# Summing the sixteen state products of the selective scan on the tensor engine through transpose-mode matmuls, with a copy and a transpose back

A Trainium2 kernel in raw Bass, reviewed for correctness before it was run.

## The reference

~~~python
import numpy as np
import jax
import jax.numpy as jnp
def _softmax(x, axis=-1):
    return jax.nn.softmax(x, axis=axis)
def _gelu(x):
    return jax.nn.gelu(x, approximate=True)
def _silu(x):
    return jax.nn.silu(x)
def _sigmoid(x):
    return jax.nn.sigmoid(x)
def _layernorm(x, axis=-1, eps=1e-5):
    m = jnp.mean(x, axis=axis, keepdims=True)
    v = jnp.var(x, axis=axis, keepdims=True)
    return (x - m) / jnp.sqrt(v + eps)
def _scatter_add(tgt, idx, src, axis=0):
    return tgt.at[idx].add(src)
def _segment_sum(src, seg, n):
    return jax.ops.segment_sum(src, seg, n)
kernel_name = 'mk_conv_preact_d2_conv_nchw512_d53f94'
def setup_inputs(seed: int = 0):
    np.random.seed(seed)
    _w = jnp.asarray
    def _rec_inputs():
        import jax
        import jax.numpy as jnp
        _gk = jax.random.key(seed)
        x = -0.0002928 + 1 * jax.random.normal(jax.random.fold_in(_gk, 1), (2, 512, 64, 64), jnp.float32)
        return x
    x = _rec_inputs()
    def _L0_conv_setup():
        import jax, jax.numpy as jnp
        import numpy as np
        DIM = 512
        D_STATE = 16
        D_CONV = 4
        D_INNER = 1024
        DT_RANK = 32
        EPS = 1e-05
        def _selective_scan(u, delta, A, Bm, Cm, D_skip):
            def step(h, inp):
                u_t, d_t, b_t, c_t = inp
                dA = jnp.exp(d_t[..., None] * A)
                dBu = (d_t * u_t)[..., None] * b_t[:, None, :]
                h = dA * h + dBu
                y = jnp.einsum('bdn,bn->bd', h, c_t)
                return (h, y)
            B, L, d = u.shape
            h0 = jnp.zeros((B, d, A.shape[1]), u.dtype)
            xs = (u.transpose(1, 0, 2), delta.transpose(1, 0, 2), Bm.transpose(1, 0, 2), Cm.transpose(1, 0, 2))
            _, ys = jax.lax.scan(step, h0, xs)
            y = ys.transpose(1, 0, 2)
            return y + u * D_skip
        def _mamba_layer(x, ln_w, ln_b, in_proj_w, conv_w, conv_b, x_proj_w, dt_proj_w, dt_proj_b, A_log, D_skip, out_proj_w):
            B, C = x.shape[:2]
            img_dims = x.shape[2:]
            xf = x.reshape(B, C, -1).transpose(0, 2, 1)
            mu = jnp.mean(xf, -1, keepdims=True)
            var = jnp.mean(jnp.square(xf - mu), -1, keepdims=True)
            xn = (xf - mu) * jax.lax.rsqrt(var + EPS) * ln_w + ln_b
            xz = xn @ in_proj_w.T
            xin, z = jnp.split(xz, 2, axis=-1)
            xc = xin.transpose(0, 2, 1)
            w = conv_w[:, None, :]
            xc = jax.lax.conv_general_dilated(xc, w, window_strides=(1,), padding=[(D_CONV - 1, 0)], feature_group_count=D_INNER, dimension_numbers=('NCH', 'OIH', 'NCH'))
            xc = jax.nn.silu(xc + conv_b[None, :, None])
            xs = xc.transpose(0, 2, 1)
            x_dbl = xs @ x_proj_w.T
            dt = x_dbl[..., :DT_RANK]
            Bm = x_dbl[..., DT_RANK:DT_RANK + D_STATE]
            Cm = x_dbl[..., DT_RANK + D_STATE:]
            delta = jax.nn.softplus(dt @ dt_proj_w.T + dt_proj_b)
            A = -jnp.exp(A_log)
            y = _selective_scan(xs, delta, A, Bm, Cm, D_skip)
            y = y * jax.nn.silu(z)
            out = y @ out_proj_w.T
            return out.transpose(0, 2, 1).reshape(B, C, *img_dims)
        key = jax.random.key(seed)
        ks = jax.random.split(key, 8)
        s = 0.02
        x = jax.random.normal(ks[0], (2, DIM, 64, 64), jnp.float32)
        in_proj_w = jax.random.normal(ks[1], (2 * D_INNER, DIM), jnp.float32) * s
        conv_w = jax.random.normal(ks[2], (D_INNER, D_CONV), jnp.float32) * 0.25
        conv_b = jnp.zeros((D_INNER,), jnp.float32)
        x_proj_w = jax.random.normal(ks[3], (DT_RANK + 2 * D_STATE, D_INNER), jnp.float32) * s
        dt_proj_w = jax.random.normal(ks[4], (D_INNER, DT_RANK), jnp.float32) * DT_RANK ** (-0.5)
        dt_proj_b = jnp.full((D_INNER,), -4.0, jnp.float32)
        A_log = jnp.log(jnp.broadcast_to(jnp.arange(1, D_STATE + 1, dtype=jnp.float32), (D_INNER, D_STATE)))
        D_skip = jnp.ones((D_INNER,), jnp.float32)
        out_proj_w = jax.random.normal(ks[5], (DIM, D_INNER), jnp.float32) * s
        ln_w = jnp.ones((DIM,), jnp.float32)
        ln_b = jnp.zeros((DIM,), jnp.float32)
        return {'x': x, 'ln_w': ln_w, 'ln_b': ln_b, 'in_proj_w': in_proj_w, 'conv_w': conv_w, 'conv_b': conv_b, 'x_proj_w': x_proj_w, 'dt_proj_w': dt_proj_w, 'dt_proj_b': dt_proj_b, 'A_log': A_log, 'D_skip': D_skip, 'out_proj_w': out_proj_w}
    _L0_conv_all = _L0_conv_setup()
    _L0_conv_in = {k: v for k, v in _L0_conv_all.items() if k in ('ln_w', 'ln_b', 'in_proj_w', 'conv_w', 'conv_b', 'x_proj_w', 'dt_proj_w', 'dt_proj_b', 'A_log', 'D_skip', 'out_proj_w', )}
    del _L0_conv_all
    def _L1_conv_setup():
        import jax, jax.numpy as jnp
        import numpy as np
        DIM = 512
        HEADS = 8
        DIM_HEAD = 64
        HIDDEN = HEADS * DIM_HEAD
        B, H, W = (16, 64, 64)
        key = jax.random.key(seed)
        k1, k2, k3, k4 = jax.random.split(key, 4)
        x = jax.random.normal(k1, (B, DIM, H, W), dtype=jnp.float32)
        w_qkv = jax.random.normal(k2, (3 * HIDDEN, DIM), dtype=jnp.float32) * (1.0 / np.sqrt(DIM))
        w_out = jax.random.normal(k3, (DIM, HIDDEN), dtype=jnp.float32) * (1.0 / np.sqrt(HIDDEN))
        b_out = jax.random.normal(k4, (DIM,), dtype=jnp.float32) * 0.01
        return {'x': x, 'w_qkv': w_qkv, 'w_out': w_out, 'b_out': b_out}
    _L1_conv_all = _L1_conv_setup()
    _L1_conv_in = {k: v for k, v in _L1_conv_all.items() if k in ('w_qkv', 'w_out', 'b_out', )}
    del _L1_conv_all
    return {
        "x": x,
        "L0_conv_ln_w": _L0_conv_in["ln_w"],
        "L0_conv_ln_b": _L0_conv_in["ln_b"],
        "L0_conv_in_proj_w": _L0_conv_in["in_proj_w"],
        "L0_conv_conv_w": _L0_conv_in["conv_w"],
        "L0_conv_conv_b": _L0_conv_in["conv_b"],
        "L0_conv_x_proj_w": _L0_conv_in["x_proj_w"],
        "L0_conv_dt_proj_w": _L0_conv_in["dt_proj_w"],
        "L0_conv_dt_proj_b": _L0_conv_in["dt_proj_b"],
        "L0_conv_A_log": _L0_conv_in["A_log"],
        "L0_conv_D_skip": _L0_conv_in["D_skip"],
        "L0_conv_out_proj_w": _L0_conv_in["out_proj_w"],
        "L1_conv_w_qkv": _L1_conv_in["w_qkv"],
        "L1_conv_w_out": _L1_conv_in["w_out"],
        "L1_conv_b_out": _L1_conv_in["b_out"],
    }
def reference(x, L0_conv_ln_w, L0_conv_ln_b, L0_conv_in_proj_w, L0_conv_conv_w, L0_conv_conv_b, L0_conv_x_proj_w, L0_conv_dt_proj_w, L0_conv_dt_proj_b, L0_conv_A_log, L0_conv_D_skip, L0_conv_out_proj_w, L1_conv_w_qkv, L1_conv_w_out, L1_conv_b_out):
    import jax
    import jax.numpy as jnp
    def _L0_conv_ref(x, ln_w, ln_b, in_proj_w, conv_w, conv_b, x_proj_w, dt_proj_w, dt_proj_b, A_log, D_skip, out_proj_w):
        import jax, jax.numpy as jnp
        import numpy as np
        DIM = 512
        D_STATE = 16
        D_CONV = 4
        D_INNER = 1024
        DT_RANK = 32
        EPS = 1e-05
        def _selective_scan(u, delta, A, Bm, Cm, D_skip):
            def step(h, inp):
                u_t, d_t, b_t, c_t = inp
                dA = jnp.exp(d_t[..., None] * A)
                dBu = (d_t * u_t)[..., None] * b_t[:, None, :]
                h = dA * h + dBu
                y = jnp.einsum('bdn,bn->bd', h, c_t)
                return (h, y)
            B, L, d = u.shape
            h0 = jnp.zeros((B, d, A.shape[1]), u.dtype)
            xs = (u.transpose(1, 0, 2), delta.transpose(1, 0, 2), Bm.transpose(1, 0, 2), Cm.transpose(1, 0, 2))
            _, ys = jax.lax.scan(step, h0, xs)
            y = ys.transpose(1, 0, 2)
            return y + u * D_skip
        def _mamba_layer(x, ln_w, ln_b, in_proj_w, conv_w, conv_b, x_proj_w, dt_proj_w, dt_proj_b, A_log, D_skip, out_proj_w):
            B, C = x.shape[:2]
            img_dims = x.shape[2:]
            xf = x.reshape(B, C, -1).transpose(0, 2, 1)
            mu = jnp.mean(xf, -1, keepdims=True)
            var = jnp.mean(jnp.square(xf - mu), -1, keepdims=True)
            xn = (xf - mu) * jax.lax.rsqrt(var + EPS) * ln_w + ln_b
            xz = xn @ in_proj_w.T
            xin, z = jnp.split(xz, 2, axis=-1)
            xc = xin.transpose(0, 2, 1)
            w = conv_w[:, None, :]
            xc = jax.lax.conv_general_dilated(xc, w, window_strides=(1,), padding=[(D_CONV - 1, 0)], feature_group_count=D_INNER, dimension_numbers=('NCH', 'OIH', 'NCH'))
            xc = jax.nn.silu(xc + conv_b[None, :, None])
            xs = xc.transpose(0, 2, 1)
            x_dbl = xs @ x_proj_w.T
            dt = x_dbl[..., :DT_RANK]
            Bm = x_dbl[..., DT_RANK:DT_RANK + D_STATE]
            Cm = x_dbl[..., DT_RANK + D_STATE:]
            delta = jax.nn.softplus(dt @ dt_proj_w.T + dt_proj_b)
            A = -jnp.exp(A_log)
            y = _selective_scan(xs, delta, A, Bm, Cm, D_skip)
            y = y * jax.nn.silu(z)
            out = y @ out_proj_w.T
            return out.transpose(0, 2, 1).reshape(B, C, *img_dims)
        return _mamba_layer(x, ln_w, ln_b, in_proj_w, conv_w, conv_b, x_proj_w, dt_proj_w, dt_proj_b, A_log, D_skip, out_proj_w)
    def _L1_conv_ref(x, w_qkv, w_out, b_out):
        import jax, jax.numpy as jnp
        import numpy as np
        DIM = 512
        HEADS = 8
        DIM_HEAD = 64
        HIDDEN = HEADS * DIM_HEAD
        B, H, W = (16, 64, 64)
        b, c, h, w = x.shape
        l = h * w
        xf = x.reshape(b, c, l)
        qkv = jnp.einsum('oc,bcl->bol', w_qkv, xf)
        q, k, v = jnp.split(qkv, 3, axis=1)
        q = q.reshape(b, HEADS, DIM_HEAD, l)
        k = jax.nn.softmax(k.reshape(b, HEADS, DIM_HEAD, l), axis=-1)
        v = v.reshape(b, HEADS, DIM_HEAD, l)
        context = jnp.einsum('bhdl,bhel->bhde', k, v)
        out = jnp.einsum('bhde,bhdl->bhel', context, q)
        out = out.reshape(b, HIDDEN, l)
        y = jnp.einsum('oc,bcl->bol', w_out, out) + b_out[None, :, None]
        return y.reshape(b, c, h, w)
    def _gn(v, G=32, eps=1e-5):
        B_, C_, H_, W_ = v.shape
        g = v.reshape(B_, G, C_ // G, H_, W_)
        m = jnp.mean(g, axis=(2, 3, 4), keepdims=True)
        s = jnp.var(g, axis=(2, 3, 4), keepdims=True)
        return ((g - m) / jnp.sqrt(s + eps)).reshape(v.shape)
    def _ln_c(v, eps=1e-6):
        m = jnp.mean(v, axis=1, keepdims=True)
        s = jnp.var(v, axis=1, keepdims=True)
        return (v - m) / jnp.sqrt(s + eps)
    def _ln_t(v, eps=1e-5):
        m = jnp.mean(v, axis=-1, keepdims=True)
        s = jnp.var(v, axis=-1, keepdims=True)
        return (v - m) / jnp.sqrt(s + eps)
    def _to_tokens(v):
        B_, C_, H_, W_ = v.shape
        return v.reshape(B_, C_, H_ * W_).transpose(0, 2, 1)
    def _from_tokens(t, like):
        B_, C_, H_, W_ = like.shape
        return t.transpose(0, 2, 1).reshape(B_, C_, H_, W_)
    x = x + _L0_conv_ref(_gn(x), L0_conv_ln_w, L0_conv_ln_b, L0_conv_in_proj_w, L0_conv_conv_w, L0_conv_conv_b, L0_conv_x_proj_w, L0_conv_dt_proj_w, L0_conv_dt_proj_b, L0_conv_A_log, L0_conv_D_skip, L0_conv_out_proj_w)
    x = x + _L1_conv_ref(_gn(x), L1_conv_w_qkv, L1_conv_w_out, L1_conv_b_out)
    return x
_drawn_inputs = setup_inputs
def setup_inputs(seed=0):
    import zlib
    import numpy as np
    out = dict(_drawn_inputs(seed))
    spreads = {'L0_conv_ln_w': (1.0, 0.6),
     'L0_conv_ln_b': (0.0, 0.8),
     'L0_conv_conv_b': (0.0, 0.458),
     'L0_conv_dt_proj_b': (-4.0, 0.6),
     'L0_conv_D_skip': (1.0, 0.6)}
    factors = {'L0_conv_x_proj_w': 8.0,
     'L0_conv_dt_proj_w': 8.0,
     'L0_conv_A_log': 8.0,
     'L1_conv_b_out': 52.056}
    for name, (base, spread) in spreads.items():
        noise = np.random.default_rng([zlib.crc32(name.encode()), seed]).standard_normal(out[name].shape)
        drawn = base * np.exp(spread * noise) if base else spread * noise
        out[name] = jnp.asarray(drawn.astype(out[name].dtype))
    for name, factor in factors.items():
        out[name] = (out[name] * factor).astype(out[name].dtype)
    return out
~~~

## The kernel before

This version passed the check below.

Parts that the change does not touch are left out, as marked.

~~~python
import concourse.bass as bass
from concourse import mybir
from concourse.alu_op_type import AluOpType
from contextlib import ExitStack
FP32 = mybir.dt.float32
FP32R = mybir.dt.float32r
ALU = mybir.AluOpType
ACT = mybir.ActivationFunctionType
AX = mybir.AxisListType
P = 128
BATCH, DIM, TOKENS = 2, 512, 4096
CT = DIM // P
T = 512
CB = TOKENS // T
CHUNKS = BATCH * CB
INNER, STATE, TAPS, RANK = 1024, 16, 4, 32
JT = INNER // P
STEPS = JT * STATE
GROUP = DIM // 32
LN_EPS = 1e-5
GN_EPS = 1e-5
H_RING, HC_RING, DA_RING = 8, 4, 3
SUM_LAG = 2
NORM, MEAN, CENTER = (4, 5, 9, 10), (6, 7, 10, 11), 15
SQUARE, VARIANCE = (17, 20), (17, 18, 20, 21)
RSTD, NEWTON, SCALE, AFFINE = 24, 26, 27, 29
OUT_MM = (tuple(range(6, 14)), (17, *range(20, 27)), tuple(range(27, 35)), (33, *range(36, 43)))
OUT_ADD = (17, 30, 39, 47)
IN_MM = tuple(42 + 8 * t for t in range(JT))
TAP3, CONV, TANH, SILU = 6, 8, 10, 12
X_MM, DBL, DT_SPLIT = (107, 108, 109, 111), 113, 114
DT_MM, SP_ABS, SP_EXP, SP_ROUND, SP_LN, SP_REST, SP_SUM, SP_DELTA = 14, 1, 3, 4, 6, 7, 9, 10
DT_MM7, SP_ABS7, SP_EXP7, SP_ROUND7, SP_LN7, SP_REST7, SP_SUM7, SP_DELTA7 = 3, 6, 7, 8, 9, 10, 11, 12
Z_MM, Z_TANH, Z_SILU = (2, 2, 2, 3), 8, 11
Y_SKIP, Y_GATE = 3, 5
def wait(engine, sem, value):
    if isinstance(value, int) and value <= 0:
        return
    engine.wait_ge(sem, value)
def group_coefficients(nc, ctx, block, name, stats, tiles, per_tile, averages, psum, scale, bias):
    mv = ctx.enter_context(nc.sbuf_tensor(f"{name}_mean_var", [P, tiles, 2], FP32))
    gm = ctx.enter_context(nc.sbuf_tensor(f"{name}_group_mean", [P, tiles], FP32))
    dev = ctx.enter_context(nc.sbuf_tensor(f"{name}_spread", [P, tiles], FP32))
    gv = ctx.enter_context(nc.sbuf_tensor(f"{name}_group_var", [P, tiles], FP32))
    tmp = ctx.enter_context(nc.sbuf_tensor(f"{name}_tmp", [P, tiles], FP32))
    v_step = ctx.enter_context(nc.semaphore(f"{name}_v_step"))
    mean_mm = ctx.enter_context(nc.semaphore(f"{name}_mean_mm"))
    var_mm = ctx.enter_context(nc.semaphore(f"{name}_var_mm"))
    a_step = ctx.enter_context(nc.semaphore(f"{name}_a_step"))
    mean_ps, var_ps = psum[:, 0:tiles], psum[:, 64:64 + tiles]
    def vector(dve, done):
        count = [0]
        def step(instruction):
            count[0] += 1
            instruction.then_inc(v_step, 1)
            dve.wait_ge(v_step, count[0])
        for i in range(tiles):
            last = dve.bn_aggr(mv[:, i, :], stats(i))
            if i < tiles - 1:
# ... lines 60 to 75 left out
    def tensor(pe):
        pe.wait_ge(v_step, tiles)
        pe.matmul(mean_ps, averages, mv[:, :, 0], start=True, stop=True).then_inc(mean_mm, 1)
        pe.wait_ge(v_step, tiles + 4)
        pe.matmul(var_ps, averages, dev[:, :], start=True, stop=True).then_inc(var_mm, 1)
    def scalar(act):
        act.wait_ge(v_step, tiles + 5)
# ... lines 83 to 86 left out
def mamba_and_linear_attention(nc, x, ln_w, ln_b, in_proj, conv_w, conv_b, x_proj, dt_proj, dt_b, a_log, d_skip,
                               out_proj, qkv, q_rows, w_out1, b_out1, out):
    x_v = x.rearrange("b (ct p) (cb t) -> b cb p ct t", p=P, t=T)
    x2_d = nc.dram_tensor("x2", [BATCH, DIM, TOKENS], FP32).ap()
    x2_v = x2_d.rearrange("b (ct p) (cb t) -> b cb ct p t", p=P, t=T)
    x_tile_v = x.rearrange("b (ct p) (cb t) -> b cb ct p t", p=P, t=T)
    bc_d = nc.dram_tensor("b_and_c_rows", [2 * STATE, T], FP32).ap()
    outer = ExitStack()
    with outer:
        def sb(name, shape, stack=outer, dtype=FP32):
            return stack.enter_context(nc.sbuf_tensor(name, shape, dtype))
        def sem(name):
            return outer.enter_context(nc.semaphore(name))
        identity = sb("identity", [P, P])
        averages = sb("averages", [P, P])
        x2_stats = sb("x2_stats", [P, CT, CHUNKS, 6])
        layer0 = ExitStack()
        with layer0:
# ... lines 105 to 113 left out
            b_ln = sb("b_ln", [P, CT], layer0)
            neg_a = sb("neg_a", [P, JT, STATE], layer0)
            channel_mean = sb("channel_mean", [P, P], layer0)
            eps = sb("eps", [P, 1], layer0)
# ... lines 118 to 140 left out
            banks = [layer0.enter_context(nc.psum_tensor(f"bank{i}", [P, T], FP32)) for i in range(8)]
# ... lines 142 to 156 left out
            with ExitStack() as setup:
# ... lines 158 to 183 left out
                def _(pool):
                    pool.memset(identity[:, :], 1.0).then_inc(consts, 1)
                    pool.memset(averages[:, :], 1.0 / GROUP).then_inc(consts, 1)
                    pool.memset(channel_mean[:, :], 1.0 / DIM).then_inc(consts, 1)
# ... lines 188 to 252 left out
            tanh_x = sem("tanh_x")
            xs_ready = sem("xs_ready")
            x_mm = sem("x_mm")
            dt_split = sem("dt_split")
            dbl_ready = sem("dbl_ready")
            bc_stored = sem("bc_stored")
            bc_loaded = [sem(f"bc_loaded{n}") for n in range(STATE)]
            dt_mm = sem("dt_mm")
            dt_read = sem("dt_read")
            sp_exp = sem("sp_exp")
            sp_step = sem("sp_step")
            sp_rest = sem("sp_rest")
            sp_ln = sem("sp_ln")
            sp_sum = sem("sp_sum")
            delta_ready = sem("delta_ready")
            z_mm = sem("z_mm")
            tanh_z = sem("tanh_z")
            zs_ready = sem("zs_ready")
            du_ready = sem("du_ready")
            da_ready = sem("da_ready")
            dbu_ready = sem("dbu_ready")
            h_ready = sem("h_ready")
            hc_ready = sem("hc_ready")
            n_summed = sem("n_summed")
            y_skip = sem("y_skip")
            gated = sem("gated")
            out_mm = sem("out_mm")
            res_loaded = [sem(f"res_loaded{i}") for i in range(2)]
            x2_ready = sem("x2_ready")
            x2_stat = sem("x2_stat")
            x2_stored = [sem(f"x2_stored{i}") for i in range(2)]
            def settle(engine, fence):
                engine.sem_inc(fence, 1)
            def chunk_loop(body):
                def on(engine):
                    body(engine, -1, False, True, False)
                    body(engine, 0, True, True, False)
                    with engine.Fori(1, CHUNKS - 1) as c:
                        body(engine, c, True, True, True)
                    body(engine, CHUNKS - 1, True, False, True)
                    body(engine, CHUNKS, False, False, True)
                return on
            with ExitStack() as main:
                block = main.enter_context(nc.Block())
                def sync_chunk(sp, c, scan, front, project):
                    f = c + 1
                    if project:
                        o = c - 1
                        for ct in range(CT + 2):
# ... lines 302 to 312 left out
                    if front:
                        wait(sp, dbu_ready, STEPS * c + STATE + 1)
                        settle(sp, sp_fence)
                        sp.wait_ge(dbl_ready, f + 1)
                        sp.dma_start(bc_d, bc_rows).then_inc(bc_stored, 16)
                        sp.wait_ge(bc_stored, 16 * (f + 1))
                        settle(sp, sp_fence)
                        for n in range(STATE):
                            wait(sp, dbu_ready, STEPS * c + (JT - 1) * STATE + n + 1)
                            wait(sp, hc_ready, STEPS * c + (JT - 1) * STATE + n + 1)
                            for k in range(2):
                                row = STATE * k + n
                                sp.dma_start(bc[:, k, n, :],
                                             bc_d[row:row + 1, :].partition_broadcast(P)).then_inc(bc_loaded[n], 16)
                def scalar_chunk(act, c, scan, front, project):
                    f = c + 1
                    for j in range(JT):
                        for n in range(STATE):
                            tile, slot = JT * c + j, STATE * j + n
                            step = STEPS * c + slot
                            if front and slot == 0:
# ... lines 334 to 369 left out
                            for t in range(JT) if front else ():
                                if slot == IN_MM[t] + TAP3:
                                    act.wait_ge(in_mm, JT * f + t + 1)
                                    wait(act, conv_step, (TAPS - 1) * (JT * f + t))
                                    act.activation(raw[:, TAPS - 1:], in_ps[t % 2][:, :], ACT.Copy)
                                    act.activation(raw[:, 0:TAPS - 1], halo[:, t, :], ACT.Copy).then_inc(raw_ready, 1)
                                    act.wait_ge(raw_ready, JT * f + t + 1)
                                    act.activation(halo[:, t, :], in_ps[t % 2][:, T - 3:T], ACT.Copy,
                                                   scale=keep_now[:, 1:2]).then_inc(halo_saved, 1)
                                    act.wait_ge(halo_saved, JT * f + t + 1)
# ... lines 380 to 387 left out
                            if front and slot == DBL:
                                act.wait_ge(x_mm, f + 1)
                                wait(act, dt_mm, JT * f)
                                wait(act, bc_stored, 16 * f)
                                act.activation(bc_rows, pa[3 * RANK:, :], ACT.Copy)
                                act.activation(dt_rows[:, :], pa[0:3 * RANK, :], ACT.Copy).then_inc(dbl_ready, 1)
                            if front if j == 7 else scan:
                                nt = tile + 1
                                dt_ps = pout if j == 7 else pb
                                jn = (j + 1) % JT
                                if n == (SP_ABS7 if j == 7 else SP_ABS):
                                    act.wait_ge(dt_mm, nt + 1)
                                    wait(act, delta_ready, nt)
                                    act.activation(sp_e[:, :], dt_ps[:, :], ACT.Abs,
                                                   bias=b_dt[:, jn:jn + 1]).then_inc(sp_exp, 1)
                                    act.activation(sp_m[:, :], dt_ps[:, :], ACT.Relu,
                                                   bias=b_dt[:, jn:jn + 1]).then_inc(dt_read, 1)
                                if n == (SP_EXP7 if j == 7 else SP_EXP):
                                    act.wait_ge(sp_exp, 2 * nt + 1)
                                    act.activation(sp_e[:, :], sp_e[:, :], ACT.Exp, scale=-1.0).then_inc(sp_exp, 1)
                                    act.wait_ge(sp_exp, 2 * nt + 2)
                                    act.activation(sp_w[:, :], sp_e[:, :], ACT.Identity,
                                                   bias=one[:, 0:1]).then_inc(sp_step, 1)
                                if n == (SP_ROUND7 if j == 7 else SP_ROUND):
                                    act.wait_ge(sp_step, 2 * nt + 1)
                                    act.activation(sp_w[:, :], sp_w[:, :], ACT.Identity,
                                                   bias=minus_one[:, 0:1]).then_inc(sp_step, 1)
                                if n == (SP_LN7 if j == 7 else SP_LN):
                                    act.activation(sp_l[:, :], sp_e[:, :], ACT.Ln, bias=one[:, 0:1]).then_inc(sp_ln, 1)
                            if scan and n == Z_TANH:
                                act.wait_ge(z_mm, tile + 1)
                                wait(act, gated, tile)
                                act.activation(zs[:, :], pb[:, :], ACT.Tanh).then_inc(tanh_z, 1)
                            if scan and n > 0 or (j > 0 and scan):
                                prev = step - 1
                                col = STATE * j + n - 1
                                act.wait_ge(h_ready, prev + 1)
                                act.activation(carry[:, col:col + 1], hs[:, (n - 1) % H_RING, T - 1:T], ACT.Copy,
                                               scale=keep_now[:, 0:1]).then_inc(carried, 1)
                            if scan and j == 0 and n == 0 and not (isinstance(c, int) and c == 0):
                                act.wait_ge(h_ready, step)
                                act.activation(carry[:, STEPS - 1:STEPS], hs[:, H_RING - 1, T - 1:T], ACT.Copy,
                                               scale=keep_now[:, 0:1]).then_inc(carried, 1)
                            if (scan or front) and j == 0 and n == 0:
                                wait(act, carried, STEPS * c)
                                wait(act, halo_saved, JT * f)
                                act.activation(keep_now[:, :], keep[:, bass.ds(c + 1, 2)], ACT.Copy).then_inc(keep_set, 1)
                                act.wait_ge(keep_set, c + 2)
                            target = slot + 2
                            if scan if target < STEPS else front:
                                jn, nn = target // STATE % JT, target % STATE
                                if nn == 0:
                                    act.wait_ge(delta_ready, tile + 2)
                                wait(act, h_ready, step + (target % STEPS < DA_RING - 1))
                                act.activation(da_ps[target % STEPS % DA_RING][:, :], delta[:, jn % 2, :], ACT.Exp,
                                               scale=neg_a[:, jn, nn:nn + 1]).then_inc(da_ready, 1)
                def vector_chunk(dve, c, scan, front, project):
                    f = c + 1
                    for j in range(JT):
                        for n in range(STATE):
                            tile, slot = JT * c + j, STATE * j + n
                            step = STEPS * c + slot
                            if front and slot == CENTER:
# ... lines 451 to 472 left out
                                    dve.wait_ge(tap3, JT * f + t + 1)
                                    k = (TAPS - 1) * (JT * f + t)
                                    for s in range(1, TAPS):
                                        wait(dve, conv_step, k + s - 1)
                                        w = w_conv[:, t, TAPS - 1 - s:TAPS - s]
                                        dve.scalar_tensor_tensor(in_ps[t % 2][:, :], raw[:, TAPS - 1 - s:TAPS - 1 - s + T], w,
                                                                 in_ps[t % 2][:, :], ALU.mult,
                                                                 ALU.add).then_inc(conv_step, 1)
                                if slot == IN_MM[t] + SILU:
                                    dve.wait_ge(tanh_x, JT * f + t + 1)
                                    half = xs[:, f % 2, t, :]
                                    dve.scalar_tensor_tensor(half, half, 1.0, in_ps[t % 2][:, :], ALU.add,
                                                             ALU.mult).then_inc(xs_ready, 1)
                            if front and slot == DT_SPLIT:
                                dve.wait_ge(dbl_ready, f + 1)
                                mid = slice(RANK, 2 * RANK)
                                dve.tensor_tensor(dt_rows[mid, :], pa[mid, :], dt_rows[mid, :],
                                                  ALU.subtract).then_inc(dt_split, 1)
                            if scan and n == Z_SILU:
                                dve.wait_ge(tanh_z, tile + 1)
                                dve.scalar_tensor_tensor(zs[:, :], zs[:, :], 1.0, pb[:, :], ALU.add,
                                                         ALU.mult).then_inc(zs_ready, 1)
                            if n == Y_SKIP and ((scan and j > 0) or (project and j == 0)):
                                jp, o = (j - 1) % JT, (c if j > 0 else c - 1)
                                dve.wait_ge(n_summed, STATE * tile)
                                dve.scalar_tensor_tensor(xs[:, o % 2, jp, :], xs[:, o % 2, jp, :], skip[:, jp:jp + 1],
                                                         y_ps[:, :], ALU.mult, ALU.add).then_inc(y_skip, 1)
                            if project and slot in OUT_ADD:
                                ct = OUT_ADD.index(slot)
                                o = c - 1
                                dve.wait_ge(out_mm, CT * o + ct + 1)
                                dve.wait_ge(res_loaded[ct % 2], 16 * (2 * o + ct // 2 + 1))
                                dve.tensor_tensor(xres[:, ct % 2, :], out_ps[ct][:, :], xres[:, ct % 2, :],
                                                  ALU.add).then_inc(x2_ready, 1)
                                dve.wait_ge(x2_ready, CT * o + ct + 1)
                                dve.bn_stats(x2_stats[:, ct, bass.ds(o, 1), :].rearrange("p a s -> p (a s)"),
                                             xres[:, ct % 2, :]).then_inc(x2_stat, 1)
                            last = j == JT - 1 and n == STATE - 1
                            if (scan and not last) or (last and front):
                                nn, jn = (n + 1) % STATE, (j + (n + 1) // STATE) % JT
                                cn = c + 1 if last else c
                                if nn == 0:
                                    wait(dve, dbu_ready, step + 1)
                                    dve.wait_ge(delta_ready, tile + 2)
                                    wait(dve, xs_ready, JT * cn + jn + 1)
                                    dve.tensor_tensor(du_ps[:, :], delta[:, jn % 2, :], xs[:, cn % 2, jn, :],
                                                      ALU.mult).then_inc(du_ready, 1)
                                    dve.wait_ge(du_ready, tile + 2)
                                if jn == 0:
                                    dve.wait_ge(bc_loaded[nn], 32 * (cn + 1))
                                wait(dve, hc_ready, step + 2 - H_RING)
                                wait(dve, carried, step + 2 - H_RING)
                                dve.tensor_tensor(hs[:, nn % H_RING, :], du_ps[:, :], bc[:, 0, nn, :],
                                                  ALU.mult).then_inc(dbu_ready, 1)
                            if scan:
                                dve.wait_ge(da_ready, step + 1)
                                dve.wait_ge(dbu_ready, step + 1)
                                dve.tensor_tensor_scan(hs[:, n % H_RING, :], da_ps[slot % DA_RING][:, :],
                                                       hs[:, n % H_RING, :],
                                                       carry[:, STATE * j + n:STATE * j + n + 1], ALU.mult,
                                                       ALU.add).then_inc(h_ready, 1)
                def gpsimd_chunk(pool, c, scan, front, project):
                    for j in range(JT):
                        for n in range(STATE):
                            tile, slot = JT * c + j, STATE * j + n
                            step = STEPS * c + slot
                            if (front if j == 7 else scan) and n == (SP_REST7 if j == 7 else SP_REST):
                                pool.wait_ge(sp_step, 2 * tile + 4)
                                pool.tensor_tensor(sp_w[:, :], sp_w[:, :], sp_e[:, :], ALU.subtract).then_inc(sp_rest, 1)
                            nt = tile + 1
                            if (front if j == 7 else scan) and n == (SP_SUM7 if j == 7 else SP_SUM):
                                pool.wait_ge(sp_ln, nt + 1)
                                pool.tensor_tensor(sp_m[:, :], sp_m[:, :], sp_l[:, :], ALU.add).then_inc(sp_sum, 1)
                            if (front if j == 7 else scan) and n == (SP_DELTA7 if j == 7 else SP_DELTA):
                                pool.wait_ge(sp_sum, nt + 1)
                                pool.wait_ge(sp_rest, nt + 1)
                                wait(pool, da_ready, STATE * (nt - 1))
                                wait(pool, du_ready, nt - 1)
                                pool.tensor_tensor(delta[:, (j + 1) % 2, :], sp_m[:, :], sp_w[:, :],
                                                   ALU.subtract).then_inc(delta_ready, 1)
                            if n == Y_GATE and ((scan and j > 0) or (project and j == 0)):
                                jp, o = (j - 1) % JT, (c if j > 0 else c - 1)
                                pool.wait_ge(y_skip, tile)
                                pool.wait_ge(zs_ready, tile)
                                pool.tensor_tensor(xs[:, o % 2, jp, :], xs[:, o % 2, jp, :], zs[:, :],
                                                   ALU.mult).then_inc(gated, 1)
                            if scan:
                                pool.wait_ge(h_ready, step + 1)
                                wait(pool, n_summed, step + 1 - HC_RING)
                                pool.tensor_tensor(hc[:, n % HC_RING, :], hs[:, n % H_RING, :], bc[:, 1, n, :],
                                                   ALU.mult).then_inc(hc_ready, 1)
                def tensor_chunk(pe, c, scan, front, project):
                    f = c + 1
                    for j in range(JT):
                        for n in range(STATE):
                            tile, slot = JT * c + j, STATE * j + n
                            step = STEPS * c + slot
                            if front and slot in MEAN:
                                ct = MEAN.index(slot)
                                pe.wait_ge(gn_applied, CT * f + ct + 1)
                                if ct == 0:
                                    wait(pe, dt_split, f)
                                mm = pe.matmul(pa[:, :], channel_mean[:, :], xn[:, f % 2, ct, :], start=ct == 0,
                                               stop=ct == CT - 1)
                                if ct == CT - 1:
                                    mm.then_inc(mean_mm, 1)
                            if front and slot in VARIANCE:
                                ct = VARIANCE.index(slot)
# ... lines 581 to 583 left out
                            for t in range(JT) if front else ():
# ... lines 585 to 587 left out
                                if ct == 0 and t < 2:
                                    pe.wait_ge(xn_ready, CT * (f + 1))
                                    wait(pe, x2_ready, CT * (c - 1) + 3 + t)
                                    if not project:
                                        pe.wait_ge(newton, 4 * f + 2)
                                elif ct == 0:
                                    pe.wait_ge(xs_ready, JT * f + t - 1)
                                mm = pe.matmul(in_ps[t % 2][:, :], w_in[:, ct, t * P:(t + 1) * P], xn[:, f % 2, ct, :],
                                               start=ct == 0, stop=ct == CT - 1)
                                if ct == CT - 1:
                                    mm.then_inc(in_mm, 1)
                            if front and slot in X_MM:
                                k = X_MM.index(slot)
                                if k == 0:
                                    pe.wait_ge(xs_ready, JT * (f + 1) - 1)
                                for t in (2 * k, 2 * k + 1):
                                    pe.wait_ge(xs_ready, JT * f + t + 1)
                                    mm = pe.matmul(pa[:, :], w_x[:, t, :], xs[:, f % 2, t, :], start=t == 0,
                                                   stop=t == JT - 1)
                                if k == 3:
                                    mm.then_inc(x_mm, 1)
                            if n == DT_MM and (scan and j < 6 or front and j == 7):
                                wait(pe, zs_ready, tile + 1 if scan else 0)
                                jd = (j + 2) % JT
                                pe.matmul(pb[:, :], w_dt[:, jd * P:(jd + 1) * P], dt_rows[:, :], start=True,
                                          stop=True).then_inc(dt_mm, 1)
                            if front and j == 7 and n == DT_MM7:
                                pe.wait_ge(dt_split, f + 1)
                                pe.wait_ge(xs_ready, JT * (f + 1))
                                pe.matmul(pout[:, :], w_dt[:, 0:P], dt_rows[:, :], start=True,
                                          stop=True).then_inc(dt_mm, 1)
                            for ct in range(CT) if scan else ():
                                if n != Z_MM[ct]:
                                    continue
                                if ct == 0:
                                    pe.wait_ge(dt_read, tile + 1 + (j < 7))
                                    wait(pe, zs_ready, tile)
                                lo = INNER + j * P
                                mm = pe.matmul(pb[:, :], w_in[:, ct, lo:lo + P], xn[:, c % 2, ct, :], start=ct == 0,
                                               stop=ct == CT - 1)
                                if ct == CT - 1:
                                    mm.then_inc(z_mm, 1)
                            for ct in range(CT) if project else ():
                                if slot not in OUT_MM[ct]:
                                    continue
                                k, o = OUT_MM[ct].index(slot), c - 1
                                if ct == 0:
                                    pe.wait_ge(gated, JT * (c - 1) + k + 1)
                                if k == 0 and ct == 0 and scan:
                                    pe.wait_ge(dt_read, JT * c + 1)
                                elif k == 0 and ct in (1, 3):
                                    pe.wait_ge(x2_ready, CT * o + ct - ct // 3)
                                elif k == 0 and ct == 2 and front:
                                    pe.wait_ge(newton, 4 * f + 2)
                                mm = pe.matmul(out_ps[ct][:, :], w_out[:, k, ct * P:(ct + 1) * P], xs[:, o % 2, k, :],
                                               start=k == 0, stop=k == JT - 1)
                                if k == JT - 1:
                                    mm.then_inc(out_mm, 1)
                            if (scan and slot >= SUM_LAG) or (project and slot < SUM_LAG):
                                js, ns = (slot - SUM_LAG) // STATE % JT, (slot - SUM_LAG) % STATE
                                pe.wait_ge(hc_ready, step - SUM_LAG + 1)
                                if ns == 0:
                                    wait(pe, y_skip, tile)
                                pe.matmul(y_ps[:, :], identity[:, :], hc[:, ns % HC_RING, :], start=ns == 0,
                                          stop=ns == STATE - 1).then_inc(n_summed, 1)
                @block.sync
                def _(sp):
                    for i in range(2):
                        sp.sem_inc(x2_stored[i], 16)
                    chunk_loop(sync_chunk)(sp)
                    for i in range(2):
                        sp.wait_ge(x2_stored[i], 16 * (CHUNKS * CT // 2 + 1))
                @block.scalar
                def _(act):
                    chunk_loop(scalar_chunk)(act)
                @block.vector
                def _(dve):
                    chunk_loop(vector_chunk)(dve)
                @block.gpsimd
                def _(pool):
                    chunk_loop(gpsimd_chunk)(pool)
                @block.tensor
                def _(pe):
                    pe.wait_ge(w_out_loaded, 16)
                    chunk_loop(tensor_chunk)(pe)
        layer1 = ExitStack()
        with layer1:
            w_k = [sb(f"w_k_{part}", [P, CT, DIM], layer1, FP32R) for part in ("high", "low")]
            w_v = [sb(f"w_v_{part}", [P, CT, DIM], layer1, FP32R) for part in ("high", "low")]
# ... lines 677 to 695 left out
            banks = [layer1.enter_context(nc.psum_tensor(f"l1_bank{i}", [P, T], FP32)) for i in range(8)]
# ... lines 697 to 715 left out
            PAIRS = CB // 2
            KEYS, VALUES, OUTPUT = range(3)
# ... lines 718 to 734 left out
            with ExitStack() as stack:
# ... lines 736 to 799 left out
                def _(act):
# ... lines 801 to 817 left out
                    act.wait_ge(w1_loaded, 16)
                    act.activation(w_k[0][:, :, :], ek[:, 0, :, :], ACT.Copy).then_inc(k_high, 1)
                    act.wait_ge(gn1_done, 1)
                    act.wait_ge(loaded[0], 16)
                    normalize(0, 0, 0, range(CT))
                    def pair(act, b, number, i):
                        for u in range(2):
# ... lines 825 to 833 left out
                            if number == KEYS:
                                for m in range(CT):
                                    act.wait_ge(k_mm, CT * a + m + 1)
                                    settle(act, act_fence)
                                    act.activation(keys[:, m, bass.ds(cb * T, T)], banks[m][:, :],
                                                   ACT.Copy).then_inc(k_copied, 1)
                            if number == VALUES:
                                for lb in range(CT):
# ... lines 842 to 847 left out
                                    act.activation(v_t[:, lb % 2, :], banks[lb % 2][:, :],
                                                   ACT.Copy).then_inc(v_copied, 1)
                    for b in range(BATCH):
                        for u in range(2):
# ... lines 852 to 861 left out
                        for ct in range(CT):
                            act.wait_ge(m_mm, CT * b + ct + 1)
                            act.activation(m_sb[0][:, ct, :], banks[ct][:, :], ACT.Copy).then_inc(m_high, 1)
                        pass_loop(pair, b, OUTPUT)(act)
                @block.vector
# ... lines 867 to 923 left out
                def _(pe):
# ... lines 925 to 927 left out
                    def context_products(block_no, lb, start, stop):
                        pe.wait_ge(v_copied, block_no + 1)
                        pe.wait_ge(ek_copied, block_no + 1)
                        for m in range(CT):
                            mm = pe.matmul(banks[4 + m][:, 0:P], v_t[:, lb % 2, m * P:(m + 1) * P],
                                           ek_t[:, lb % 2, m * P:(m + 1) * P], start=start, stop=stop)
                        mm.then_inc(ctx_mm, 1)
                    def pair(pe, b, number, i):
                        for u in range(2):
# ... lines 937 to 946 left out
                            if number == VALUES:
                                for lb in range(CT):
# ... lines 949 to 956 left out
                                    for m in range(CT):
                                        mm = pe.transpose(banks[2 + lb % 2][:, m * P:(m + 1) * P],
                                                          ek[:, u, m, lb * P:(lb + 1) * P], identity[:, :])
                                    mm.then_inc(tr_mm, 1)
                                    first = isinstance(i, int) and i == 0 and u == 0
                                    if not (first and lb == 0):
# ... lines 963 to 973 left out
                    for b in range(BATCH):
# ... lines 975 to 982 left out
                        for m in range(CT):
                            pe.wait_ge(ctx_copied, 2 * CT * b + 2 * m + 2)
                            pe.matmul(banks[m][:, :], context[:, m, :], w_o[:, m, :], start=True,
                                      stop=True).then_inc(g_mm, 1)
                        pe.wait_ge(g_ready, CT * (b + 1))
                        for ct in range(CT):
                            for m in range(CT):
                                mm = pe.matmul(banks[ct][:, :], w_q[:, m, ct * P:(ct + 1) * P], g_sb[:, m, :],
                                               start=m == 0, stop=m == CT - 1)
                            mm.then_inc(m_mm, 1)
                        pe.wait_ge(m_ready, CT * (b + 1))
                        pass_loop(pair, b, OUTPUT)(pe)
def kernel(**inputs):
# ... lines 996 to 1023 left out
    for name, a in laid.items():
        a = _np.ascontiguousarray(a)
        arrays[f"in_{name}"] = a
        args.append(nc.dram_tensor(f"in_{name}", a.shape, _mybir.dt.from_np(a.dtype), kind="ExternalInput").ap())
    args.append(nc.dram_tensor("out_0", (2, 512, 4096), _mybir.dt.float32, kind="ExternalOutput").ap())
# ... lines 1029 to 1032 left out
~~~

## The change

The sum over the sixteen states of `hc` was an fp32 identity matmul per state, which is slow for plain data movement. The new version feeds each 128-column block of `hc` as the stationary operand of an fp32 transpose-mode matmul, so that the transposed products add up in `y_ps`. After the last state the scalar engine copies the transposed sum into the idle `sp_l` buffer, and the tensor engine transposes it back into `y_ps` for the skip term. The skip and gate steps move one slot later to make room.

~~~diff
--- before.py
+++ after.py
@@ -20,8 +20,9 @@
 LN_EPS = 1e-5
 GN_EPS = 1e-5
 H_RING, HC_RING, DA_RING = 8, 4, 3
 SUM_LAG = 2
+BLOCKS = T // P
 NORM, MEAN, CENTER = (4, 5, 9, 10), (6, 7, 10, 11), 15
 SQUARE, VARIANCE = (17, 20), (17, 18, 20, 21)
 RSTD, NEWTON, SCALE, AFFINE = 24, 26, 27, 29
 OUT_MM = (tuple(range(6, 14)), (17, *range(20, 27)), tuple(range(27, 35)), (33, *range(36, 43)))
@@ -31,9 +32,9 @@
 X_MM, DBL, DT_SPLIT = (107, 108, 109, 111), 113, 114
 DT_MM, SP_ABS, SP_EXP, SP_ROUND, SP_LN, SP_REST, SP_SUM, SP_DELTA = 14, 1, 3, 4, 6, 7, 9, 10
 DT_MM7, SP_ABS7, SP_EXP7, SP_ROUND7, SP_LN7, SP_REST7, SP_SUM7, SP_DELTA7 = 3, 6, 7, 8, 9, 10, 11, 12
 Z_MM, Z_TANH, Z_SILU = (2, 2, 2, 3), 8, 11
-Y_SKIP, Y_GATE = 3, 5
+Y_COPY, Y_SKIP, Y_GATE = 2, 4, 6
 def wait(engine, sem, value):
     if isinstance(value, int) and value <= 0:
         return
     engine.wait_ge(sem, value)
@@ -273,8 +274,10 @@
             dbu_ready = sem("dbu_ready")
             h_ready = sem("h_ready")
             hc_ready = sem("hc_ready")
             n_summed = sem("n_summed")
+            y_copied = sem("y_copied")
+            y_back = sem("y_back")
             y_skip = sem("y_skip")
             gated = sem("gated")
             out_mm = sem("out_mm")
             res_loaded = [sem(f"res_loaded{i}") for i in range(2)]
@@ -412,9 +415,14 @@
                                     act.wait_ge(sp_step, 2 * nt + 1)
                                     act.activation(sp_w[:, :], sp_w[:, :], ACT.Identity,
                                                    bias=minus_one[:, 0:1]).then_inc(sp_step, 1)
                                 if n == (SP_LN7 if j == 7 else SP_LN):
+                                    wait(act, y_back, tile)
                                     act.activation(sp_l[:, :], sp_e[:, :], ACT.Ln, bias=one[:, 0:1]).then_inc(sp_ln, 1)
+                            if n == Y_COPY and ((scan and j > 0) or (project and j == 0)):
+                                act.wait_ge(n_summed, STATE * tile)
+                                act.wait_ge(sp_sum, tile)
+                                act.activation(sp_l[:, :], y_ps[:, :], ACT.Copy).then_inc(y_copied, 1)
                             if scan and n == Z_TANH:
                                 act.wait_ge(z_mm, tile + 1)
                                 wait(act, gated, tile)
                                 act.activation(zs[:, :], pb[:, :], ACT.Tanh).then_inc(tanh_z, 1)
@@ -493,9 +501,9 @@
                                 dve.scalar_tensor_tensor(zs[:, :], zs[:, :], 1.0, pb[:, :], ALU.add,
                                                          ALU.mult).then_inc(zs_ready, 1)
                             if n == Y_SKIP and ((scan and j > 0) or (project and j == 0)):
                                 jp, o = (j - 1) % JT, (c if j > 0 else c - 1)
-                                dve.wait_ge(n_summed, STATE * tile)
+                                dve.wait_ge(y_back, tile)
                                 dve.scalar_tensor_tensor(xs[:, o % 2, jp, :], xs[:, o % 2, jp, :], skip[:, jp:jp + 1],
                                                          y_ps[:, :], ALU.mult, ALU.add).then_inc(y_skip, 1)
                             if project and slot in OUT_ADD:
                                 ct = OUT_ADD.index(slot)
@@ -647,10 +655,22 @@
                                 js, ns = (slot - SUM_LAG) // STATE % JT, (slot - SUM_LAG) % STATE
                                 pe.wait_ge(hc_ready, step - SUM_LAG + 1)
                                 if ns == 0:
                                     wait(pe, y_skip, tile)
-                                pe.matmul(y_ps[:, :], identity[:, :], hc[:, ns % HC_RING, :], start=ns == 0,
-                                          stop=ns == STATE - 1).then_inc(n_summed, 1)
+                                for q in range(BLOCKS):
+                                    mm = pe.matmul(y_ps[:, q * P:(q + 1) * P],
+                                                   hc[:, ns % HC_RING, q * P:(q + 1) * P], identity[:, :],
+                                                   start=ns == 0 and q == 0, stop=ns == STATE - 1,
+                                                   is_transpose=True, skip_group_check=True)
+                                mm.then_inc(n_summed, 1)
+                                if ns == STATE - 1:
+                                    pe.wait_ge(y_copied, tile)
+                                    for q in range(BLOCKS):
+                                        mm = pe.matmul(y_ps[:, q * P:(q + 1) * P],
+                                                       sp_l[:, q * P:(q + 1) * P], identity[:, :],
+                                                       start=q == 0, stop=True, is_transpose=True,
+                                                       skip_group_check=True)
+                                    mm.then_inc(y_back, 1)
                 @block.sync
                 def _(sp):
                     for i in range(2):
                         sp.sem_inc(x2_stored[i], 16)
~~~

## The check

The check is the build for the chip, then a run in the instruction-level simulator with its race detector on. The run must end, and the outputs must be finite and agree with the reference within bounds. The ways it can end:

A. it passes
B. a data race: two accesses to the same memory (SBUF, PSUM or DRAM) that nothing orders, a PSUM bank conflict among them
C. a semaphore race: a wait that different increments can meet, or an increment or clear that is not ordered with a wait and can change what the wait sees
D. deadlock or hang: instructions wait on each other for ever, whether the build finds the cycle, the simulator stops, or the run times out
E. NaN or inf turns up in an output or on the way
F. wrong values: finite, but they differ from the reference by more than the check allows
G. a read of memory that was never written or still holds another tile's data, or an access out of bounds
H. the build refuses the kernel: no space, an operand or instruction that the hardware rules do not allow, or a check of the builder such as low-precision accumulation
I. the chip stops the program with an error

## The review, before the run

**Accumulating through transposes (least trusted).** Each state issues four matmuls with `is_transpose=True`, and only `ns == 0 and q == 0` has `start`. The Trainium skill (PSUM page) says a `first_mm` clears the written bits of the whole 2 KiB bank over the quadrants written. `y_ps` is 512 fp32 columns, one bank, so q=1..3 of state 0 find clear bits and overwrite. States 1 to 15 then add. A `start` on every q would have wiped its neighbours' bits.

The same page says 1- and 2-byte transposes never accumulate, and that an fp32 transpose sets the bits. Adding by fp32 transposes is therefore implied there, not stated outright. `identity` and `y_ps` are FP32; `hc` and `sp_l` are declared in omitted lines but appear to be FP32. `skip_group_check=True` covers the odd group shape. If the simulator or builder treats transposes as overwrite-only, this fails.

**Algebra.** `hc_block.T @ I` puts tokens on partitions and channels on columns. The second pass transposes each block back in place. Its `start=q==0` clears the bank again, so q=1..3 overwrite.

**Counts.** State 15 of a tile is summed at slot 16·(js+1)+1, where `tile` is already the next index, so `n_summed` reaches 16·tile. The ACT copy at n=2 waits for exactly that and raises `y_copied` to tile. PE waits `y_copied, tile`, then raises `y_back` to tile. DVE waits `y_back, tile` at n=4.
- Chunk 0, j=0 has no copy, no back pass and no skip, on every engine.
- Chunk 16 has j=0 only, with tile=128. `sp_sum` ends at 16·7+16=128, so `act.wait_ge(sp_sum, tile)` is met.

**`sp_l` reuse.** `sp_sum >= tile` looks one short, since the last Pool read before the copy raises it to tile+1. The gap is closed elsewhere. At n=14 of the previous tile ACT executes `act.wait_ge(delta_ready, tile + 2)`, and Pool's delta follows `pool.wait_ge(sp_sum, nt + 1)`. In the last chunk j=7 has neither Ln nor sum, so j=6's wait suffices.

The next Ln waits `y_back, tile`, which protects PE's read. The copy at chunk 16 follows chunk 15's j=7 copy with no Ln between. `n_summed` 2048 lies behind `y_skip` 127, which lies behind `y_back` 127, so that reuse is ordered too.

**`y_ps`.** The order is PE writes, ACT read (`n_summed`), PE writes (`y_copied`), DVE read (`y_back`), then the next state 0 (`wait(pe, y_skip, tile)`). No two engines hold the bank at once.

**`hc` ring.** `n_summed` is raised by the last of the four blocks, so Pool's `step + 1 - HC_RING` wait still covers all reads.

**Deadlock.** PE now stalls at n=1 until ACT reaches n=2.
- ACT needs scan n=0 and older matmuls: `dt_mm` tile+2 comes from n=14 of the previous tile, `x_mm` from slot 111 before slot 113, and `in_mm` for slot 48 from before PE's slot 49.
- DVE needs dA for n=2 and 3, issued by ACT at n=0 and 1, before it waits at n=4.
- Pool can run n=0..3 with `n_summed` at 16·tile, and blocks at n=4 until PE's state 0, which needs only DVE's n=4.
- Gate at n=6 precedes the z tanh at n=8, and output matmul k=7 at slot 13. No cycle found.

**Shapes and space.** Operands are [128,128] in SBUF (Pool uses both buffers, so neither is PSUM), with outputs of 128 columns in one bank. There is no new buffer and only two new semaphores.

**Numerics.** The sum stays fp32; the copy and transposes move values only.

Chances: A 0.72, B 0.05, C 0.02, D 0.04, E 0.01, F 0.09, G 0.01, H 0.05, I 0.01.
Forecast: A.

## The result

The version passed the check. It also gave the right result on a Trainium2 chip.

## Which parts matter

Each of these was run through the same check:

- the change without its part at lines 416 to 417 (from `act.activation(sp_l[:, :], sp_e[:, :], ACT.Ln, bias=one[:, 0:1]).then_`) of the kernel before: deadlocked ("DeadlockException: Deadlock detected! / simulate(): machine quiescent with 18 timeline(s) still parked — deadlock: /   core 0 I-287: parked on SemWait { wait: SyncWait { sync_type: semaphore, id: 138, ant_name: Some("dbl_ready"), wait_mode: sem_ge_imm, wait_value: Some(2), wait_reg: None }, receive_overhead_ns: 0 }")
- the change without its part at lines 651 to 652 (from `pe.matmul(y_ps[:, :], identity[:, :], hc[:, ns % HC_RING, :], start=ns`) of the kernel before: deadlocked ("DeadlockException: Deadlock detected! / simulate(): machine quiescent with 53 timeline(s) still parked — deadlock: /   core 0 I-17041: parked on DeviceAcquire { device: Engine { engine: Activation, component: WAIT_STAGE }, role: OTHER, parts: DeviceParts { mask: 65535, mode: 0 } }")

## Why

**Adding through transposes.** All four blocks of a tile share the bank `y_ps`, and within the sum only the first one of state 0 opens it: `start=ns == 0 and q == 0`. By the Trainium skill's PSUM page, that flag clears the written bits of the whole bank. Blocks 1 to 3 of state 0 therefore overwrite, and states 1 to 15 add. With `start=ns == 0`, block 3's flag would clear the bits of blocks 0 to 2, state 1 would overwrite them, and state 0 would vanish there: finite, wrong values (not run). The page says 1- and 2-byte transposes never accumulate and that an fp32 one sets the bit. That fp32 transposes add is now supported by the passing check and the right chip result. The declaration of `hc` is left out.

**The way back.** `start=q==0` clears the bank again, so the four back transposes overwrite. Without a start they would add onto the transposed sum (not run).

**`y_ps` between engines.** PE raises `n_summed` to 16·tile at n=1. ACT copies behind `act.wait_ge(n_summed, STATE * tile)`, and PE overwrites behind `pe.wait_ge(y_copied, tile)`. DVE reads behind `dve.wait_ge(y_back, tile)`, and the next state 0 waits `wait(pe, y_skip, tile)`. Had DVE kept its old `n_summed` wait, nothing in the printed code would have held its read behind the back transposes (not run).

**`sp_l`.** Pool's first sum, at tile -1, raises `sp_sum` to 1, so the sum in tile-1 raises it to tile+1. `act.wait_ge(sp_sum, tile)` is one short for most tiles. At n=14 of tile-1, ACT has already passed `act.wait_ge(delta_ready, tile + 2)`, there tile+1. That delta follows `pool.wait_ge(sp_sum, nt + 1)`, also tile+1. At tile 128 the last sum was in tile 126, so the copy's own wait is exact.

Before the next Ln, `wait(act, y_back, tile)` orders PE's read. By the code the order also exists without it. ACT's carry at n=5 waits for the scan of n=4, which DVE issues after its `y_back` wait, and the Ln comes at n=6 or 9. Removing that wait alone was not run.

**Runs with a part left out.** The part at lines 416 to 417 appears to take in both the `Y_COPY` block and the Ln wait. Without the block nothing raises `y_copied`. In code order PE stands at n=1 of tile 1, at `pe.wait_ge(y_copied, tile)`, before the transposes that raise `y_back`. DVE then stands at n=4, before its scan. The printed waiter, `dbl_ready` at 2, belongs to chunk 0 (f=1). SP can get there, since `dbu_ready` reaches 17 at slot 15, while ACT raises `dbl_ready` only at slot 113.

Without the part at lines 651 to 652, the old matmul still feeds `n_summed` and nothing raises `y_back`. DVE stands at n=4 of tile 1, before that slot's scan. ACT, at n=5, waits for that scan in `act.wait_ge(h_ready, prev + 1)`. The message shows only an occupied ACT wait stage, which fits.

Both runs fit the reading that copy and back transposes form one chain. Neither tests the start flags or the reuse of `sp_l`.

**Room in the pipeline.** PE stops at state 0 (n=2) until DVE's skip at n=4. Pool's ring of four lets it finish n=0 to 3 meanwhile. At n=4 it needs `n_summed` 16·tile+1, which follows that skip.

**Not settled.** Whether the change saves time is not shown.

## On a chip

The version also gave the right result on a Trainium2 chip, so adding by fp32 transposes is not left to the simulator alone; the skill's PSUM page only implies it. How many chip runs there were, and over what inputs, is not shown. The order between engines rests on the semaphore waits in the code rather than on timing.

## The review in hindsight

The forecast was right. The deciding step was to follow the written bits of one bank over four blocks and sixteen states. From `start=ns == 0 and q == 0` the review got "q=1..3 of state 0 find clear bits and overwrite", and it said openly that addition by fp32 transposes was implied rather than stated.

The second good step was the wait on `sp_sum`, seen as one short. The review did not call it a race; it found the order in ACT's earlier `delta_ready` wait and treated the last chunk separately.

One place was left shallower than it could be. "The next Ln waits `y_back, tile`, which protects PE's read" is true, but ACT's carry at n=5 already orders the same read through DVE's scan. The verdict does not change. It does matter for judging which waits the kernel cannot do without.

## What to carry to other kernels

When several matmuls or fp32 transposes build up separate columns of one PSUM bank in accumulation groups that are open at once, let only the first issued in that bank and those 32-partition quadrants carry the start flag, and check the written bits block by block and that the first one covers every quadrant the later ones write; by the skill's PSUM page 1- and 2-byte transposes never accumulate. When a result takes a detour through another engine and back, move each later reader's wait to the last step of the detour. In the two runs with a part left out, the step that raises a semaphore was gone while a later wait on it stayed, and the kernel deadlocked; a missing wait need not stop anything and can leave a race instead. When a wait looks one short, look for an earlier wait on the same engine that already covers the missing count.
